# A change to a kernel

A Trainium2 kernel in raw Bass. Each change is traced through the code before it is run; then its result is given, and at the end why.

## The kernel

This version passes the check below.

~~~python
import concourse.bass as bass
from concourse import mybir
from contextlib import ExitStack
F32 = mybir.dt.float32
F32R = mybir.dt.float32r
BF16 = mybir.dt.bfloat16
I32 = mybir.dt.int32
ALU = mybir.AluOpType
ACT = mybir.ActivationFunctionType
AX = mybir.AxisListType
P = 128
LANES = 2
HALF_STEPS = 2
QUAD_STEPS = 2 * HALF_STEPS
COLS = HALF_STEPS * LANES * P
HOLD = 2.0 ** 100
def gru_kernel(nc, item_his, seq_lens, embedding, gate_kernel, gate_bias, cand_kernel, cand_bias, out):
    B, T = item_his.shape
    N_ITEMS, D = embedding.shape
    H = cand_bias.shape[0]
    GROUPS = B // P
    assert GROUPS == 4 and H == P and 2 * D == P
    STEPS = 2 * T + 4 * QUAD_STEPS
    MASK_BLOCKS = -(-STEPS // P)
    REC = T + 2
    MAX_TURN = T // QUAD_STEPS + 1
    MAX_QUADS = MAX_TURN + T // QUAD_STEPS
    TURN_BITS = MAX_TURN.bit_length()
    QUAD_SHIFT = QUAD_STEPS.bit_length() - 1
    COPY_BITS = 4
    EARLY = 3 * HALF_STEPS
    assert EARLY <= 2 * QUAD_STEPS
    TURN_BLOCKS = -(-(MAX_QUADS + 2) // P)
    sorted_dram = nc.dram_tensor("sorted_dram", [B, REC], I32, kind="Internal").ap()
    ended_dram = nc.dram_tensor("ended_dram", [MASK_BLOCKS * P, LANES * P], BF16, kind="Internal").ap()
    turn_dram = nc.dram_tensor("turn_dram", [TURN_BLOCKS * P, LANES * P], I32, kind="Internal").ap()
    ctx = ExitStack()
    with ctx:
        def sb(name, shape, dt):
            return ctx.enter_context(nc.sbuf_tensor(name, shape, dt))
        def pb(name):
            return ctx.enter_context(nc.psum_tensor(name, [P, COLS], F32))
        def sem(name):
            return ctx.enter_context(nc.semaphore(name))
        len_row_i = sb("len_row_i", [P, B], I32)
        key_row = sb("key_row", [P, B], F32)
        number_row = sb("number_row", [P, B], F32)
        records = sb("records", [P, GROUPS, REC], I32)
        wrap = sb("wrap", [P, GROUPS, T], F32)
        number_col = sb("number_col", [P, GROUPS], F32)
        key_col = sb("key_col", [P, GROUPS], F32)
        above = sb("above", [P, B], F32)
        rank_f = sb("rank_f", [P, GROUPS], F32)
        ranked = sb("ranked", [P, GROUPS, REC], I32)
        items = sb("items", [P, LANES, STEPS], I32)
        shifted = sb("shifted", [P, LANES, STEPS], I32)
        early_items = sb("early_items", [P, LANES, EARLY], I32)
        turns_first = sb("turns_first", [P, LANES], I32)
        turn_col = sb("turn_col", [P, LANES], I32)
        turn_col_1 = sb("turn_col_1", [P, LANES], I32)
        turn_col_f = sb("turn_col_f", [P, LANES], F32)
        turn_bits = sb("turn_bits", [P, TURN_BITS, LANES], I32)
        before_turn = sb("before_turn", [P, LANES, T], I32)
        upper = sb("upper", [P, GROUPS], F32)
        place_f = sb("place_f", [P, GROUPS], F32)
        place_i = sb("place_i", [P, GROUPS], I32)
        to_place = sb("to_place", [P, GROUPS, B], F32)
        len_wide = sb("len_wide", [P, GROUPS, P], F32)
        early_f = sb("early_f", [P, GROUPS, EARLY + 1], F32)
        early = sb("early", [P, GROUPS, EARLY + 1], I32)
        mirror = sb("mirror", [P, GROUPS], F32)
        len_f = sb("len_f", [P, GROUPS], F32)
        ones = sb("ones", [P, P], F32)
        zeros = sb("zeros", [P, P], F32)
        ident = sb("ident", [P, P], F32)
        len_row = sb("len_row", [P, GROUPS, P], F32)
        len_up = sb("len_up", [P, GROUPS, P], I32)
        quad_row = sb("quad_row", [P, GROUPS, P], I32)
        turn_step = sb("turn_step", [P, LANES, P], F32)
        column_quads = sb("column_quads", [P, LANES, P], F32)
        most = sb("most", [P, 1], F32)
        counts = sb("counts", [P, 1], I32)
        second_end = sb("second_end", [P, LANES, P], F32)
        step_col = sb("step_col", [P, MASK_BLOCKS], F32)
        first_over = [sb(f"first_over{i}", [P, LANES, P], F32) for i in range(2)]
        past_turn = [sb(f"past_turn{i}", [P, LANES, P], F32) for i in range(2)]
        second_on = [sb(f"second_on{i}", [P, LANES, P], F32) for i in range(2)]
        ended = sb("ended", [P, MASK_BLOCKS, LANES * P], BF16)
        turns = sb("turns", [P, TURN_BLOCKS, LANES * P], I32)
        w_x = sb("w_x", [P, 3 * H], F32)
        w_x_hi = sb("w_x_hi", [P, 3 * H], F32R)
        w_x_lo = sb("w_x_lo", [P, 3 * H], F32R)
        w_h = sb("w_h", [P, 3 * H], F32)
        bias_row = sb("bias_row", [1, 3 * H], F32)
        bias_rest = sb("bias_rest", [1, 2, 3 * H], F32)
        bias_part = sb("bias_part", [1, 4, 3 * H], BF16)
        bias_w = sb("bias_w", [4, 3 * H], BF16)
        turn_now = sb("turn_now", [P, LANES, P], I32)
        item_now = [sb(f"item_now{j}", [P, 4], I32) for j in range(2)]
        x_raw = [sb(f"x_raw{j}", [P, 4, D], F32) for j in range(2)]
        x_split = [sb(f"x_split{j}", [P, 4, 2, D], F32) for j in range(2)]
        x_parts = [sb(f"x_parts{j}", [P, COLS], F32R) for j in range(2)]
        aux = [sb(f"aux{j}", [4, COLS], BF16) for j in range(2)]
        h = [sb(f"h{l}", [P, P], F32) for l in range(LANES)]
        r_gate = [sb(f"r_gate{l}", [P, P], F32) for l in range(LANES)]
        u_gate = [sb(f"u_gate{l}", [P, P], F32) for l in range(LANES)]
        rh = [sb(f"rh{l}", [P, P], F32) for l in range(LANES)]
        fresh = [sb(f"fresh{l}", [P, P], F32) for l in range(LANES)]
        kept = [sb(f"kept{l}", [P, P], F32) for l in range(LANES)]
        cand = [sb(f"cand{l}", [P, P], F32) for l in range(LANES)]
        first_final = [sb(f"first_final{l}", [P, P], F32) for l in range(LANES)]
        final_rows = sb("final_rows", [P, GROUPS, H], F32)
        RC = [[pb(f"RC{l}{j}") for j in range(2)] for l in range(LANES)]
        U = [pb(f"U{l}") for l in range(LANES)]
        xT = [pb(f"xT{j}") for j in range(2)]
        s_in_len = sem("in_len")
        s_in_his = sem("in_his")
        s_in_w = sem("in_w")
        s_in_bias = sem("in_bias")
        s_bias_rows = sem("bias_rows")
        s_const = sem("const")
        s_pool = sem("pool_chain")
        s_dve = sem("dve_chain")
        s_w_hi = sem("w_x_hi_ready")
        s_w_lo = sem("w_x_lo_ready")
        s_bias = sem("bias_parts_ready")
        s_ends = sem("ends_ready")
        s_cleared = sem("first_final_cleared")
        s_ended_rest = sem("ended_rest_ready")
        s_rank = sem("rank_ready")
        s_scattered = sem("scattered")
        s_ranked = sem("ranked_landed")
        s_to_place = sem("to_place_ready")
        s_lens = sem("lens_spread")
        s_counts = sem("counts_ready")
        s_early = sem("early_items_ready")
        s_items = sem("items_ready")
        s_ended = sem("ended_ready")
        s_ended_out = sem("ended_stored")
        s_aux = sem("aux_ready")
        s_item_now = sem("item_now_ready")
        s_item_seen = sem("item_now_seen")
        s_x = [sem(f"x_landed{j}") for j in range(2)]
        s_end = [sem(f"ended_landed{j}") for j in range(2)]
        s_xT = sem("xT_ready")
        s_hi = sem("hi_ready")
        s_lo = sem("lo_ready")
        s_parts = sem("x_parts_ready")
        s_xu = sem("x_update_done")
        s_h = [sem(f"h_ready{l}") for l in range(LANES)]
        s_rpre = [sem(f"r_pre{l}") for l in range(LANES)]
        s_upre = [sem(f"u_pre{l}") for l in range(LANES)]
        s_cpre = [sem(f"c_pre{l}") for l in range(LANES)]
        s_r = [sem(f"r_gate{l}") for l in range(LANES)]
        s_u = [sem(f"u_gate{l}") for l in range(LANES)]
        s_c = [sem(f"c_ready{l}") for l in range(LANES)]
        s_rh = [sem(f"rh_ready{l}") for l in range(LANES)]
        s_kept = [sem(f"kept_ready{l}") for l in range(LANES)]
        s_fresh = [sem(f"fresh_ready{l}") for l in range(LANES)]
        s_zeroed = sem("turned_zeroed")
        s_turns = sem("turns_ready")
        s_turns_out = sem("turns_stored")
        s_turn = sem("turn_landed")
        s_turn_seen = sem("turn_seen")
        s_final = sem("final_transposed")
        s_rows = sem("final_rows_ready")
        s_act = sem("act_table")
        s_out = sem("out_stored")
        s_loads_over = sem("loads_over")
        block = ctx.enter_context(nc.Block())
        def pair(lane):
            return slice(lane * HALF_STEPS * P, (lane + 1) * HALF_STEPS * P)
        def r_col(step):
            return slice(step * P, (step + 1) * P)
        def c_col(step):
            return r_col(HALF_STEPS + step)
        def quads(eng):
            eng.wait_ge(s_counts, 1)
            return eng.value_load(counts[0:1, 0:1], min_val=1, max_val=MAX_QUADS)
        def ended_block(eng, i, link, blk):
            now = step_col[:, blk:blk + 1]
            firsts = slice(0, LANES)
            eng.tensor_scalar(first_over[i][:, :, :], len_row[:, firsts, :], now, None, ALU.is_le)
            link(eng.tensor_scalar(past_turn[i][:, :, :], turn_step[:, :, :], now, None, ALU.is_le))
            link(eng.tensor_tensor(second_on[i][:, :, :], past_turn[i][:, :, :], first_over[i][:, :, :], ALU.subtract))
            link(eng.tensor_scalar(past_turn[i][:, :, :], second_end[:, :, :], now, None, ALU.is_le))
            return eng.tensor_tensor(ended[:, blk, :].rearrange("p (l b) -> p l b", l=LANES),
                                     past_turn[i][:, :, :], second_on[i][:, :, :], ALU.subtract)
        @block.sync
        def _(sp):
            lens_1 = seq_lens.rearrange("(o b) -> o b", o=1)
            sp.dma_start(len_row_i[:, :], lens_1.to_broadcast([P, B])).then_inc(s_in_len, 16)
            sp.dma_start(records[:, :, T], seq_lens.rearrange("(p g) -> p g", g=GROUPS),
                         allow_slow_non_contiguous=True).then_inc(s_in_len, 16)
            sp.dma_start(records[:, :, 0:T], item_his.rearrange("(p g) t -> p g t", g=GROUPS)).then_inc(s_in_his, 16)
            for half in range(2):
                rows = slice(half * D, half * D + D)
                sp.dma_start(w_x[rows, 0:2 * H], gate_kernel[0:D, :]).then_inc(s_in_w, 16)
                sp.dma_start(w_x[rows, 2 * H:3 * H], cand_kernel[0:D, :]).then_inc(s_in_w, 16)
            sp.dma_start(w_h[:, 0:2 * H], gate_kernel[D:D + H, :]).then_inc(s_in_w, 16)
            sp.dma_start(w_h[:, 2 * H:3 * H], cand_kernel[D:D + H, :]).then_inc(s_in_w, 16)
            sp.dma_start(bias_row[:, 0:2 * H], gate_bias.rearrange("(o b) -> o b", o=1)).then_inc(s_in_bias, 16)
            sp.dma_start(bias_row[:, 2 * H:3 * H], cand_bias.rearrange("(o b) -> o b", o=1)).then_inc(s_in_bias, 16)
            sp.wait_ge(s_scattered, 16 * GROUPS)
            sp.dma_start(ranked[:, :, :], sorted_dram.rearrange("(g p) c -> p g c", p=P)).then_inc(s_ranked, 16)
            sp.wait_ge(s_bias, 1)
            for row in range(4):
                sp.dma_start(bias_w[row:row + 1, :], bias_part[0:1, row, :]).then_inc(s_bias_rows, 16)
            def store_ended(blk):
                sp.dma_start(ended_dram[blk * P:(blk + 1) * P, :], ended[:, blk, :]).then_inc(s_ended_out, 16)
            def store_turns(blk):
                sp.wait_ge(s_turns, blk + 1)
                sp.dma_start(turn_dram[blk * P:(blk + 1) * P, :], turns[:, blk, :]).then_inc(s_turns_out, 16)
            def load_turn(quad):
                row = turn_dram[bass.ds(quad, 1), :]
                sp.dma_start(turn_now[:, :, :].rearrange("p l b -> p (l b)"),
                             row.to_broadcast([P, LANES * P])).then_inc(s_turn, 16)
            def load_ended(j, first_step):
                rows = ended_dram[bass.ds(first_step, HALF_STEPS), :].rearrange("s (l b) -> l s b", l=LANES)
                sp.dma_start(aux[j][3:4, :].rearrange("o (l s b) -> o l s b", l=LANES, b=P),
                             rows.unsqueeze(0)).then_inc(s_end[j], 16)
            sp.wait_ge(s_ended, 1)
            store_ended(0)
            store_turns(0)
            sp.wait_ge(s_aux, 1)
            sp.wait_ge(s_ended_out, 16)
            load_ended(0, 0)
            load_ended(1, HALF_STEPS)
            sp.wait_ge(s_turns_out, 16)
            load_turn(1)
            for blk in range(1, TURN_BLOCKS):
                store_turns(blk)
            for blk in range(1, MASK_BLOCKS):
                sp.wait_ge(s_ended_rest, blk)
                store_ended(blk)
            n = quads(sp)
            sp.wait_ge(s_ended_out, 16 * MASK_BLOCKS)
            sp.wait_ge(s_turns_out, 16 * TURN_BLOCKS)
            with sp.Fori(0, n) as q:
                for j in range(2):
                    sp.wait_ge(s_xu, 2 * q + j + 1)
                    load_ended(j, q * QUAD_STEPS + QUAD_STEPS + j * HALF_STEPS)
                sp.wait_ge(s_zeroed, q + 1)
                load_turn(q + 2)
            sp.wait_ge(s_end[0], 16 * n + 16)
            sp.wait_ge(s_end[1], 16 * n + 16)
            sp.wait_ge(s_turn, 16 * n + 16)
            sp.sem_inc(s_loads_over, 1)
        @block.gpsimd
        def _(pool):
            nc.gpsimd.iota(number_row[:, :], pattern=[[1, B]], base=0, channel_multiplier=0,
                           allow_small_or_imprecise_dtypes=True).then_inc(s_const, 1)
            nc.gpsimd.iota(number_col[:, :], pattern=[[1, GROUPS]], base=0, channel_multiplier=GROUPS,
                           allow_small_or_imprecise_dtypes=True).then_inc(s_const, 1)
            nc.gpsimd.iota(records[:, :, T + 1], pattern=[[1, GROUPS]], base=0,
                           channel_multiplier=GROUPS).then_inc(s_const, 1)
            chain = [0]
            def link(ins):
                chain[0] += 1
                ins.then_inc(s_pool, 1)
                pool.wait_ge(s_pool, chain[0])
            link(nc.gpsimd.memset(ident[:, :], 0.0))
            nc.gpsimd.affine_select(out=ident[:, :], in_=ident[:, :], compare_op=ALU.not_equal, fill=1.0,
                                    base=0, pattern=[[-1, P]], channel_multiplier=1).then_inc(s_const, 1)
            nc.gpsimd.memset(zeros[:, :], 0.0)
            nc.gpsimd.memset(ones[:, :], 1.0).then_inc(s_const, 1)
            nc.gpsimd.iota(step_col[:, :], pattern=[[P, MASK_BLOCKS]], base=0, channel_multiplier=1,
                           allow_small_or_imprecise_dtypes=True).then_inc(s_const, 1)
            for j in range(2):
                last = nc.gpsimd.memset(aux[j][:, :], 1.0)
            last.then_inc(s_aux, 1)
            nc.gpsimd.memset(items[:, :, :].rearrange("p l s -> p (l s)"), 0)
            nc.gpsimd.memset(shifted[:, :, :].rearrange("p l s -> p (l s)"), 0).then_inc(s_const, 1)
            link(nc.gpsimd.memset(bias_part[0:1, 3, :], 0.0))
            link(nc.gpsimd.memset(bias_part[0:1, 3, H:2 * H], HOLD))
            for l in range(LANES):
                nc.gpsimd.memset(h[l][:, :], 0.0).then_inc(s_h[l], 1)
                last = nc.gpsimd.memset(first_final[l][:, :], 0.0)
            last.then_inc(s_cleared, 1)
            for g in range(GROUPS):
                pool.wait_ge(s_rank, g + 1)
                pool.indirect_dma_start(sorted_dram[:, :], bass.IndirectOffsetOnAxis(place_i[:, g:g + 1], 0),
                                        records[:, g, :], None).then_inc(s_scattered, 16)
            def gather(j, k, table, first_step):
                now = nc.gpsimd.tensor_copy(item_now[j][:, :].rearrange("p (l s) -> p l s", l=LANES),
                                            table[:, :, bass.ds(first_step, HALF_STEPS)])
                now.then_inc(s_item_now, 1)
                pool.wait_ge(s_item_now, k + 1)
                pool.sem_inc(s_item_seen, 1)
                for c in range(4):
                    pool.indirect_dma_start(x_raw[j][:, c, :], None, embedding[:, :],
                                            bass.IndirectOffsetOnAxis(item_now[j][:, c:c + 1], 0)).then_inc(s_x[j], 16)
            pool.wait_ge(s_in_bias, 32)
            link(nc.gpsimd.tensor_copy(bias_part[0:1, 0, :], bias_row[:, :]))
            link(nc.gpsimd.tensor_tensor(bias_rest[:, 0, :], bias_row[:, :], bias_part[0:1, 0, :], ALU.subtract))
            link(nc.gpsimd.tensor_copy(bias_part[0:1, 1, :], bias_rest[:, 0, :]))
            link(nc.gpsimd.tensor_tensor(bias_rest[:, 1, :], bias_rest[:, 0, :], bias_part[0:1, 1, :], ALU.subtract))
            nc.gpsimd.tensor_copy(bias_part[0:1, 2, :], bias_rest[:, 1, :]).then_inc(s_bias, 1)
            pool.wait_ge(s_early, 1)
            gather(0, 0, early_items, 0)
            gather(1, 1, early_items, HALF_STEPS)
            pool.wait_ge(s_lo, 1)
            gather(0, 2, early_items, 2 * HALF_STEPS)
            pool.wait_ge(s_ends, 1)
            for blk in range(1, MASK_BLOCKS):
                ended_block(nc.gpsimd, 1, link, blk).then_inc(s_ended_rest, 1)
                pool.wait_ge(s_ended_rest, blk)
            n = quads(pool)
            pool.wait_ge(s_items, 1)
            with pool.Fori(0, n) as q:
                for j in range(2):
                    pool.wait_ge(s_lo, 2 * q + j + 2)
                    gather(1 - j, 2 * q + j + 3, items, q * QUAD_STEPS + (j + 3) * HALF_STEPS)
            for g in range(GROUPS):
                pool.wait_ge(s_rows, g + 1)
                pool.indirect_dma_start(out[:, :], bass.IndirectOffsetOnAxis(ranked[:, g, T + 1:T + 2], 0),
                                        final_rows[:, g, :], None).then_inc(s_out, 16)
            pool.wait_ge(s_out, 16 * GROUPS)
        @block.tensor
        def _(pe):
            for g in range(GROUPS):
                pe.wait_ge(s_to_place, g + 1)
                last = nc.tensor.matmul(xT[1][:, :], len_wide[:, g, :], to_place[:, g, :],
                                        start=g == 0, stop=g == GROUPS - 1)
            last.then_inc(s_lens, 1)
            for to in range(GROUPS):
                cols = slice(to * (EARLY + 1), (to + 1) * (EARLY + 1))
                for g in range(GROUPS):
                    last = nc.tensor.matmul(xT[0][:, cols], to_place[:, g, to * P:(to + 1) * P], early_f[:, g, :],
                                            start=to + g == 0, stop=True, skip_group_check=True)
            last.then_inc(s_lens, 1)
            pe.wait_ge(s_bias_rows, 64)
            pe.wait_ge(s_w_lo, 1)
            n = quads(pe)
            def transposes(j, lane):
                for c in range(lane * HALF_STEPS, (lane + 1) * HALF_STEPS):
                    rows = x_split[j][:, c, :, :].rearrange("b t d -> b (t d)")
                    last = nc.tensor.transpose(xT[j][:, c * P:(c + 1) * P], rows, ident[:, :])
                return last
            def x_side(out_cols, gate, lane, j, start):
                w = slice(gate * H, (gate + 1) * H)
                nc.tensor.matmul(out_cols, w_x_hi[:, w], x_parts[j][:, pair(lane)], start=start, stop=False,
                                 skip_group_check=True)
                nc.tensor.matmul(out_cols, w_x_lo[:, w], x_parts[j][:, pair(lane)], start=False, stop=False,
                                 skip_group_check=True)
                return nc.tensor.matmul(out_cols, bias_w[:, w], aux[j][:, pair(lane)], start=False, stop=False,
                                        skip_group_check=True)
            def x_reset(j, lane):
                return x_side(RC[lane][j][:, 0:HALF_STEPS * P], 0, lane, j, True)
            def x_candidate(j, lane):
                return x_side(RC[lane][j][:, HALF_STEPS * P:], 2, lane, j, False)
            def x_update(j, lane):
                return x_side(U[lane][:, 0:HALF_STEPS * P], 1, lane, j, True)
            def x_wait(j, k, ended_landed):
                pe.wait_ge(s_parts, LANES * k + LANES)
                pe.wait_ge(s_end[j], ended_landed)
            def recur(out_cols, gate, operand):
                w = slice(gate * H, (gate + 1) * H)
                return nc.tensor.matmul(out_cols, w_h[:, w], operand, start=False, stop=True, skip_group_check=True)
            def reset(j, step, lane, s):
                pe.wait_ge(s_h[lane], s + 1)
                recur(RC[lane][j][:, r_col(step)], 0, h[lane][:, :]).then_inc(s_rpre[lane], 1)
            def update(step, lane):
                recur(U[lane][:, r_col(step)], 1, h[lane][:, :]).then_inc(s_upre[lane], 1)
            def candidate(j, step, lane, s):
                pe.wait_ge(s_rh[lane], s + 1)
                recur(RC[lane][j][:, c_col(step)], 2, rh[lane][:, :]).then_inc(s_cpre[lane], 1)
            for k in range(2):
                pe.wait_ge(s_lo, k + 1)
                transposes(k, 0)
                transposes(k, 1).then_inc(s_xT, 1)
            x_wait(0, 0, 16)
            for l in range(LANES):
                x_reset(0, l)
                x_candidate(0, l)
            reset(0, 0, 0, 0)
            with pe.Fori(0, n) as q:
                for j in range(2):
                    i = 1 - j
                    k = 2 * q + j
                    s = q * QUAD_STEPS + j * HALF_STEPS
                    x_update(j, 0)
                    update(0, 0)
                    candidate(j, 0, 0, s)
                    x_wait(i, k + 1, (q + j + 1) * 16)
                    x_reset(i, 0)
                    reset(j, 0, 1, s)
                    x_update(j, 1).then_inc(s_xu, 1)
                    update(0, 1)
                    pe.wait_ge(s_lo, k + 3)
                    transposes(j, 0)
                    reset(j, 1, 0, s + 1)
                    candidate(j, 0, 1, s)
                    update(1, 0)
                    transposes(j, 1).then_inc(s_xT, 1)
                    x_reset(i, 1)
                    candidate(j, 1, 0, s + 1)
                    x_candidate(i, 0)
                    reset(j, 1, 1, s + 1)
                    update(1, 1)
                    x_candidate(i, 1)
                    reset(i, 0, 0, s + 2)
                    candidate(j, 1, 1, s + 1)
            for l in range(LANES):
                pe.wait_ge(s_h[l], n * QUAD_STEPS + 1)
            pe.wait_ge(s_parts, LANES * (2 * n + 2))
            for g, state in enumerate((first_final[0], first_final[1], h[0], h[1])):
                nc.tensor.transpose(xT[1][:, g * P:(g + 1) * P], state[:, :], ident[:, :]).then_inc(s_final, 1)
        @block.scalar
        def _(act):
            def high_part(j, k, landed, transposed):
                act.wait_ge(s_x[j], landed)
                act.wait_ge(s_xT, transposed)
                nc.scalar.copy(x_split[j][:, :, 0, :].bitcast(F32R), x_raw[j][:, :, :]).then_inc(s_hi, 1)
            def operand(j, lane, k):
                act.wait_ge(s_xT, k + 1)
                nc.scalar.copy(x_parts[j][:, pair(lane)], xT[j][:, pair(lane)]).then_inc(s_parts, 1)
            def reset(j, step, lane, s):
                act.wait_ge(s_rpre[lane], s + 1)
                nc.scalar.activation(r_gate[lane][:, :], RC[lane][j][:, r_col(step)], ACT.Sigmoid).then_inc(s_r[lane], 1)
            def update(step, lane, s):
                act.wait_ge(s_upre[lane], s + 1)
                nc.scalar.activation(u_gate[lane][:, :], U[lane][:, r_col(step)], ACT.Sigmoid).then_inc(s_u[lane], 1)
            def candidate(j, step, lane, s):
                act.wait_ge(s_cpre[lane], s + 1)
                nc.scalar.activation(cand[lane][:, :], RC[lane][j][:, c_col(step)], ACT.Tanh).then_inc(s_c[lane], 1)
            act.wait_ge(s_const, 5)
            nc.scalar.activation(r_gate[0][:, 0:1], ones[:, 0:1], ACT.Sigmoid).then_inc(s_act, 1)
            act.wait_ge(s_in_w, 96)
            nc.scalar.copy(w_x_hi[:, :], w_x[:, :]).then_inc(s_w_hi, 1)
            n = quads(act)
            high_part(0, 0, 64, 0)
            high_part(1, 1, 64, 0)
            high_part(0, 2, 128, 1)
            for k in range(2):
                for lane in range(LANES):
                    operand(k, lane, k)
            reset(0, 0, 0, 0)
            with act.Fori(0, n) as q:
                for j in range(2):
                    i = 1 - j
                    k = 2 * q + j
                    s = q * QUAD_STEPS + j * HALF_STEPS
                    update(0, 0, s)
                    candidate(j, 0, 0, s)
                    high_part(i, k + 3, (q + j + 2) * 64, k + 2)
                    reset(j, 0, 1, s)
                    update(0, 1, s)
                    reset(j, 1, 0, s + 1)
                    candidate(j, 0, 1, s)
                    update(1, 0, s + 1)
                    operand(j, 0, k + 2)
                    candidate(j, 1, 0, s + 1)
                    operand(j, 1, k + 2)
                    reset(j, 1, 1, s + 1)
                    update(1, 1, s + 1)
                    reset(i, 0, 0, s + 2)
                    candidate(j, 1, 1, s + 1)
        @block.vector
        def _(dve):
            chain = [0]
            def link(ins):
                chain[0] += 1
                ins.then_inc(s_dve, 1)
                dve.wait_ge(s_dve, chain[0])
            dve.wait_ge(s_in_len, 32)
            dve.wait_ge(s_const, 3)
            top = float(T)
            for g_len, g_num, key in ((len_row_i[:, :], number_row[:, :], key_row[:, :]),
                                      (records[:, :, T], number_col[:, :], key_col[:, :])):
                link(nc.vector.tensor_scalar(key, g_len, top, 0.0, ALU.min, ALU.max))
                if g_len.shape[1] == GROUPS:
                    link(nc.vector.tensor_copy(early_f[:, :, EARLY], key))
                link(nc.vector.scalar_tensor_tensor(key, key, float(B), g_num, ALU.mult, ALU.subtract))
            for g in range(GROUPS):
                link(nc.vector.tensor_scalar(above[:, :], key_row[:, :], key_col[:, g:g + 1], None, ALU.is_gt,
                                             ALU.add, accum_out=rank_f[:, g:g + 1]))
            link(nc.vector.tensor_scalar(upper[:, :], rank_f[:, :], float(B // 2), None, ALU.is_ge))
            link(nc.vector.tensor_scalar(mirror[:, :], rank_f[:, :], -2.0, float(B + B // 2 - 1), ALU.mult, ALU.add))
            link(nc.vector.tensor_tensor(mirror[:, :], mirror[:, :], upper[:, :], ALU.mult))
            nc.vector.tensor_tensor(place_i[:, :], rank_f[:, :], mirror[:, :], ALU.add)
            nc.vector.tensor_tensor(place_f[:, :], rank_f[:, :], mirror[:, :], ALU.add)
            dve.wait_ge(s_in_his, 16)
            for g in range(GROUPS):
                his = records[:, g, 0:T]
                link(nc.vector.tensor_scalar(wrap[:, g, :], his, 0.0, float(N_ITEMS), ALU.is_lt, ALU.mult))
                link(nc.vector.tensor_tensor(wrap[:, g, :], wrap[:, g, :], his, ALU.add))
                nc.vector.tensor_scalar(his, wrap[:, g, :], 0.0, float(N_ITEMS - 1), ALU.max,
                                        ALU.min).then_inc(s_rank, 1)
            dve.wait_ge(s_rank, GROUPS)
            dve.wait_ge(s_const, 6)
            nc.vector.tensor_copy(early_f[:, :, 0:EARLY], records[:, :, 0:EARLY])
            for g in range(GROUPS):
                nc.vector.tensor_scalar(len_wide[:, g, :], ones[:, :], early_f[:, g, EARLY:EARLY + 1], None, ALU.mult)
                nc.vector.tensor_scalar(to_place[:, g, :], number_row[:, :], place_f[:, g:g + 1], None,
                                        ALU.is_equal).then_inc(s_to_place, 1)
            dve.wait_ge(s_w_hi, 1)
            nc.vector.tensor_tensor(w_x_lo[:, :], w_x[:, :], w_x_hi[:, :].bitcast(F32),
                                    ALU.subtract).then_inc(s_w_lo, 1)
            dve.wait_ge(s_lens, 1)
            first, second = slice(0, LANES), slice(LANES, 2 * LANES)
            spread = xT[1][:, :].rearrange("p (g b) -> p g b", g=GROUPS)
            nc.vector.tensor_scalar(len_up[:, first, :], spread[:, first, :], float(QUAD_STEPS), None, ALU.add)
            nc.vector.tensor_scalar(len_up[:, second, :], spread[:, second, :], float(QUAD_STEPS - 1), None, ALU.add)
            link(nc.vector.tensor_copy(len_row[:, :, :], spread))
            dve.wait_ge(s_lens, 2)
            link(nc.vector.tensor_copy(early[:, :, :], xT[0][:, 0:GROUPS * (EARLY + 1)].rearrange(
                "p (g c) -> p g c", g=GROUPS)))
            nc.vector.tensor_copy(early_items[:, :, :], early[:, first, 0:EARLY])
            link(nc.vector.tensor_scalar(turn_col_1[:, :], early[:, first, EARLY], QUAD_SHIFT, None,
                                         ALU.logical_shift_right))
            nc.vector.tensor_scalar(turn_col[:, :], turn_col_1[:, :], 1.0, None, ALU.add)
            link(nc.vector.tensor_scalar(turns_first[:, :], turn_col_1[:, :], 0.0, None, ALU.is_equal))
            nc.vector.copy_predicated(early_items[:, :, QUAD_STEPS:],
                                      turns_first[:, :].unsqueeze(2).to_broadcast([P, LANES, EARLY - QUAD_STEPS]),
                                      early[:, second, 0:EARLY - QUAD_STEPS]).then_inc(s_early, 1)
            for k in range(TURN_BITS):
                nc.vector.tensor_scalar(turn_bits[:, k, :], turn_col[:, :], k, 1,
                                        ALU.logical_shift_right, ALU.bitwise_and)
            link(nc.vector.tensor_scalar(turn_col_f[:, :], turn_col[:, :], float(QUAD_STEPS), None, ALU.mult))
            for l in range(LANES):
                link(nc.vector.tensor_scalar(before_turn[:, l, :], number_row[:, 0:T], turn_col_f[:, l:l + 1], None, ALU.is_lt))
            link(nc.vector.tensor_scalar(quad_row[:, :, :], len_up[:, :, :], QUAD_SHIFT, None, ALU.logical_shift_right))
            turn_row = quad_row[:, first, :]
            nc.vector.tensor_scalar(turn_step[:, :, :], turn_row, float(QUAD_STEPS), None, ALU.mult)
            link(nc.vector.tensor_tensor(column_quads[:, :, :], turn_row, quad_row[:, second, :], ALU.add))
            link(nc.vector.reduce_max(most[:, :], column_quads[:, :, :], AX.XY))
            nc.vector.tensor_copy(counts[:, :], most[:, :]).then_inc(s_counts, 1)
            nc.vector.tensor_tensor(second_end[:, :, :], len_row[:, second, :], turn_step[:, :, :],
                                    ALU.add).then_inc(s_ends, 1)
            dve.wait_ge(s_ends, 1)
            def turns_block(blk):
                nc.vector.tensor_scalar(turns[:, blk, :].rearrange("p (l b) -> p l b", l=LANES), turn_row,
                                        step_col[:, blk:blk + 1], None, ALU.is_equal).then_inc(s_turns, 1)
            def low_part(j, k):
                dve.wait_ge(s_hi, k + 1)
                nc.vector.tensor_tensor(x_split[j][:, :, 1, :], x_raw[j][:, :, :], x_split[j][:, :, 0, :],
                                        ALU.subtract).then_inc(s_lo, 1)
            ended_block(nc.vector, 0, link, 0).then_inc(s_ended, 1)
            for blk in range(TURN_BLOCKS):
                turns_block(blk)
            dve.wait_ge(s_ranked, 16)
            dve.wait_ge(s_const, 7)
            src, reach = ranked[:, second, 0:T], T
            for k in range(TURN_BITS):
                shift = QUAD_STEPS << k
                bit = turn_bits[:, k, :].unsqueeze(2)
                if k < COPY_BITS:
                    dst = items if k % 2 == (COPY_BITS - 1) % 2 else shifted
                    link(nc.vector.tensor_copy(dst[:, :, 0:reach], src[:, :, 0:reach]))
                    link(nc.vector.copy_predicated(dst[:, :, shift:shift + reach], bit.to_broadcast([P, LANES, reach]),
                                                   src[:, :, 0:reach]))
                    src = dst
                else:
                    to = min(STEPS, reach + shift)
                    while to > shift:
                        begin = max(shift, (to - 1) // shift * shift)
                        link(nc.vector.copy_predicated(items[:, :, begin:to], bit.to_broadcast([P, LANES, to - begin]),
                                                       items[:, :, begin - shift:to - shift]))
                        to = begin
                reach = min(STEPS, reach + shift)
                if k == 1:
                    low_part(0, 0)
                if k == COPY_BITS:
                    low_part(1, 1)
            nc.vector.copy_predicated(items[:, :, 0:T], before_turn[:, :, :], ranked[:, first, 0:T]).then_inc(s_items, 1)
            dve.wait_ge(s_cleared, 1)
            def reset(lane, s):
                dve.wait_ge(s_r[lane], s + 1)
                nc.vector.tensor_tensor(rh[lane][:, :], r_gate[lane][:, :], h[lane][:, :],
                                        ALU.mult).then_inc(s_rh[lane], 1)
            def keep(lane, s):
                dve.wait_ge(s_u[lane], s + 1)
                nc.vector.tensor_tensor(kept[lane][:, :], u_gate[lane][:, :], h[lane][:, :],
                                        ALU.mult).then_inc(s_kept[lane], 1)
            def turn(lane, s):
                dve.wait_ge(s_h[lane], s + 1)
                dve.wait_ge(s_kept[lane], s + 1)
                dve.sem_inc(s_turn_seen, 1)
                nc.vector.copy_predicated(first_final[lane][:, :], turn_now[:, lane, :], h[lane][:, :])
                return nc.vector.copy_predicated(kept[lane][:, :], turn_now[:, lane, :], zeros[:, :])
            def blend(lane, s):
                dve.wait_ge(s_c[lane], s + 1)
                nc.vector.scalar_tensor_tensor(fresh[lane][:, :], u_gate[lane][:, :], 1.0, cand[lane][:, :],
                                               ALU.subtract, ALU.mult).then_inc(s_fresh[lane], 1)
            def new_state(lane, s):
                dve.wait_ge(s_fresh[lane], s + 1)
                nc.vector.tensor_tensor(h[lane][:, :], kept[lane][:, :], fresh[lane][:, :],
                                        ALU.subtract).then_inc(s_h[lane], 1)
            n = quads(dve)
            low_part(0, 2)
            reset(0, 0)
            with dve.Fori(0, n) as q:
                for j in range(2):
                    for step in range(HALF_STEPS):
                        s = q * QUAD_STEPS + j * HALF_STEPS + step
                        last = j == 1 and step == HALF_STEPS - 1
                        keep(0, s)
                        if last:
                            dve.wait_ge(s_turn, 16 * q + 16)
                            turn(0, s)
                        blend(0, s)
                        new_state(0, s)
                        reset(1, s)
                        keep(1, s)
                        if last:
                            turn(1, s).then_inc(s_zeroed, 1)
                        if j != step:
                            low_part(1 - j, 2 * q + j + 3)
                        reset(0, s + 1)
                        blend(1, s)
                        new_state(1, s)
            dve.wait_ge(s_final, GROUPS)
            for g in range(GROUPS):
                nc.vector.tensor_copy(final_rows[:, g, :], xT[1][:, g * P:(g + 1) * P]).then_inc(s_rows, 1)
_INS = ["r_item_his", "r_seq_lens", "L0_rec_embedding", "L0_rec_gate_kernel", "L0_rec_gate_bias",
        "L0_rec_cand_kernel", "L0_rec_cand_bias"]
def kernel(**inputs):
    import numpy as _np
    import concourse.bacc as _bacc
    from concourse import mybir as _mybir
    from concourse.bass_utils import run_bass_kernel_spmd as _run
    nc = _bacc.Bacc("TRN2", target_bir_lowering=False, num_devices=1)
    arrays, args = {}, []
    for name in _INS:
        a = _np.ascontiguousarray(inputs[name])
        arrays[f"in_{name}_dram"] = a
        args.append(nc.dram_tensor(f"in_{name}_dram", a.shape, _mybir.dt.from_np(a.dtype), kind="ExternalInput").ap())
    shape = (inputs["r_item_his"].shape[0], inputs["L0_rec_cand_bias"].shape[0])
    args.append(nc.dram_tensor("out_0_dram", shape, _mybir.dt.float32, kind="ExternalOutput").ap())
    gru_kernel(nc, *args)
    r = _run(nc, [arrays], core_ids=[0])
    return r.results[0]["out_0_dram"]
~~~

## The check

Each version is built for the chip and then run in the instruction-level simulator with its race detector on. The run must end, and the outputs must be finite and agree with the reference within bounds. A version can fail by a data race, a semaphore race, a deadlock, NaN or inf, wrong values, a read of memory that it has not written, or a refusal by the build. The simulator fills memory that was never written with NaN and refuses most reads of bytes that still belong to an earlier tile.

## Change 1, to the kernel above

~~~diff
--- before.py
+++ after.py
@@ -64,9 +64,12 @@
         upper = sb("upper", [P, GROUPS], F32)
         place_f = sb("place_f", [P, GROUPS], F32)
         place_i = sb("place_i", [P, GROUPS], I32)
-        to_place = sb("to_place", [P, GROUPS, B], F32)
-        len_wide = sb("len_wide", [P, GROUPS, P], F32)
+        to_place = sb("to_place", [P, GROUPS, B], BF16)
+        len_wide = sb("len_wide", [P, GROUPS, P], BF16)
         early_f = sb("early_f", [P, GROUPS, EARLY + 1], F32)
+        early_rest = sb("early_rest", [P, GROUPS, EARLY + 1], F32)
+        early_part = sb("early_part", [P, GROUPS, 3, EARLY + 1], BF16)
+        early_sum = sb("early_sum", [P, GROUPS, 3, EARLY + 1], F32)
         early = sb("early", [P, GROUPS, EARLY + 1], I32)
         mirror = sb("mirror", [P, GROUPS], F32)
         len_f = sb("len_f", [P, GROUPS], F32)
@@ -82,9 +85,8 @@
         counts = sb("counts", [P, 1], I32)
         second_end = sb("second_end", [P, LANES, P], F32)
         step_col = sb("step_col", [P, MASK_BLOCKS], F32)
-        first_over = [sb(f"first_over{i}", [P, LANES, P], F32) for i in range(2)]
-        past_turn = [sb(f"past_turn{i}", [P, LANES, P], F32) for i in range(2)]
-        second_on = [sb(f"second_on{i}", [P, LANES, P], F32) for i in range(2)]
+        first_over = sb("first_over", [P, MASK_BLOCKS, LANES * P], F32)
+        second_on = sb("second_on", [P, MASK_BLOCKS, LANES * P], F32)
         ended = sb("ended", [P, MASK_BLOCKS, LANES * P], BF16)
         turns = sb("turns", [P, TURN_BLOCKS, LANES * P], I32)
         w_x = sb("w_x", [P, 3 * H], F32)
@@ -126,13 +128,13 @@
         s_bias = sem("bias_parts_ready")
         s_ends = sem("ends_ready")
         s_cleared = sem("first_final_cleared")
-        s_ended_rest = sem("ended_rest_ready")
         s_rank = sem("rank_ready")
         s_scattered = sem("scattered")
         s_ranked = sem("ranked_landed")
         s_to_place = sem("to_place_ready")
         s_lens = sem("lens_spread")
         s_counts = sem("counts_ready")
+        s_early_parts = sem("early_parts_ready")
         s_early = sem("early_items_ready")
         s_items = sem("items_ready")
         s_ended = sem("ended_ready")
@@ -177,15 +179,6 @@
         def quads(eng):
             eng.wait_ge(s_counts, 1)
             return eng.value_load(counts[0:1, 0:1], min_val=1, max_val=MAX_QUADS)
-        def ended_block(eng, i, link, blk):
-            now = step_col[:, blk:blk + 1]
-            firsts = slice(0, LANES)
-            eng.tensor_scalar(first_over[i][:, :, :], len_row[:, firsts, :], now, None, ALU.is_le)
-            link(eng.tensor_scalar(past_turn[i][:, :, :], turn_step[:, :, :], now, None, ALU.is_le))
-            link(eng.tensor_tensor(second_on[i][:, :, :], past_turn[i][:, :, :], first_over[i][:, :, :], ALU.subtract))
-            link(eng.tensor_scalar(past_turn[i][:, :, :], second_end[:, :, :], now, None, ALU.is_le))
-            return eng.tensor_tensor(ended[:, blk, :].rearrange("p (l b) -> p l b", l=LANES),
-                                     past_turn[i][:, :, :], second_on[i][:, :, :], ALU.subtract)
         @block.sync
         def _(sp):
             lens_1 = seq_lens.rearrange("(o b) -> o b", o=1)
@@ -231,7 +224,7 @@
             for blk in range(1, TURN_BLOCKS):
                 store_turns(blk)
             for blk in range(1, MASK_BLOCKS):
-                sp.wait_ge(s_ended_rest, blk)
+                sp.wait_ge(s_ended, blk + 1)
                 store_ended(blk)
             n = quads(sp)
             sp.wait_ge(s_ended_out, 16 * MASK_BLOCKS)
@@ -301,10 +294,6 @@
             gather(1, 1, early_items, HALF_STEPS)
             pool.wait_ge(s_lo, 1)
             gather(0, 2, early_items, 2 * HALF_STEPS)
-            pool.wait_ge(s_ends, 1)
-            for blk in range(1, MASK_BLOCKS):
-                ended_block(nc.gpsimd, 1, link, blk).then_inc(s_ended_rest, 1)
-                pool.wait_ge(s_ended_rest, blk)
             n = quads(pool)
             pool.wait_ge(s_items, 1)
             with pool.Fori(0, n) as q:
@@ -324,9 +313,11 @@
                                         start=g == 0, stop=g == GROUPS - 1)
             last.then_inc(s_lens, 1)
             for to in range(GROUPS):
-                cols = slice(to * (EARLY + 1), (to + 1) * (EARLY + 1))
+                cols = slice(to * 3 * (EARLY + 1), (to + 1) * 3 * (EARLY + 1))
+                if to == 0:
+                    pe.wait_ge(s_early_parts, 1)
                 for g in range(GROUPS):
-                    last = nc.tensor.matmul(xT[0][:, cols], to_place[:, g, to * P:(to + 1) * P], early_f[:, g, :],
+                    last = nc.tensor.matmul(xT[0][:, cols], to_place[:, g, to * P:(to + 1) * P], early_part[:, g, :, :].rearrange("p t c -> p (t c)"),
                                             start=to + g == 0, stop=True, skip_group_check=True)
             last.then_inc(s_lens, 1)
             pe.wait_ge(s_bias_rows, 64)
@@ -494,6 +485,11 @@
                 nc.vector.tensor_scalar(len_wide[:, g, :], ones[:, :], early_f[:, g, EARLY:EARLY + 1], None, ALU.mult)
                 nc.vector.tensor_scalar(to_place[:, g, :], number_row[:, :], place_f[:, g:g + 1], None,
                                         ALU.is_equal).then_inc(s_to_place, 1)
+            link(nc.vector.tensor_copy(early_part[:, :, 0, :], early_f[:, :, :]))
+            link(nc.vector.tensor_tensor(early_rest[:, :, :], early_f[:, :, :], early_part[:, :, 0, :], ALU.subtract))
+            link(nc.vector.tensor_copy(early_part[:, :, 1, :], early_rest[:, :, :]))
+            nc.vector.tensor_tensor(early_part[:, :, 2, :], early_rest[:, :, :], early_part[:, :, 1, :],
+                                    ALU.subtract).then_inc(s_early_parts, 1)
             dve.wait_ge(s_w_hi, 1)
             nc.vector.tensor_tensor(w_x_lo[:, :], w_x[:, :], w_x_hi[:, :].bitcast(F32),
                                     ALU.subtract).then_inc(s_w_lo, 1)
@@ -504,8 +500,10 @@
             nc.vector.tensor_scalar(len_up[:, second, :], spread[:, second, :], float(QUAD_STEPS - 1), None, ALU.add)
             link(nc.vector.tensor_copy(len_row[:, :, :], spread))
             dve.wait_ge(s_lens, 2)
-            link(nc.vector.tensor_copy(early[:, :, :], xT[0][:, 0:GROUPS * (EARLY + 1)].rearrange(
-                "p (g c) -> p g c", g=GROUPS)))
+            link(nc.vector.tensor_copy(early_sum[:, :, :, :], xT[0][:, 0:GROUPS * 3 * (EARLY + 1)].rearrange(
+                "p (g t c) -> p g t c", g=GROUPS, t=3)))
+            link(nc.vector.tensor_tensor(early_rest[:, :, :], early_sum[:, :, 1, :], early_sum[:, :, 2, :], ALU.add))
+            link(nc.vector.tensor_tensor(early[:, :, :], early_rest[:, :, :], early_sum[:, :, 0, :], ALU.add))
             nc.vector.tensor_copy(early_items[:, :, :], early[:, first, 0:EARLY])
             link(nc.vector.tensor_scalar(turn_col_1[:, :], early[:, first, EARLY], QUAD_SHIFT, None,
                                          ALU.logical_shift_right))
@@ -529,6 +527,23 @@
             nc.vector.tensor_tensor(second_end[:, :, :], len_row[:, second, :], turn_step[:, :, :],
                                     ALU.add).then_inc(s_ends, 1)
             dve.wait_ge(s_ends, 1)
+            def ended_blocks(begin, end):
+                for stage in range(3):
+                    for blk in range(begin, end):
+                        now = step_col[:, blk:blk + 1]
+                        over, on = first_over[:, blk, :], second_on[:, blk, :]
+                        if stage == 0:
+                            last = nc.vector.tensor_scalar(over, len_row[:, first, :].rearrange("p l b -> p (l b)"),
+                                                           now, None, ALU.is_le)
+                        elif stage == 1:
+                            last = nc.vector.scalar_tensor_tensor(on, turn_step[:, :, :].rearrange("p l b -> p (l b)"),
+                                                                  now, over, ALU.is_le, ALU.subtract)
+                        else:
+                            nc.vector.scalar_tensor_tensor(ended[:, blk, :],
+                                                           second_end[:, :, :].rearrange("p l b -> p (l b)"),
+                                                           now, on, ALU.is_le, ALU.subtract).then_inc(s_ended, 1)
+                    if stage < 2:
+                        link(last)
             def turns_block(blk):
                 nc.vector.tensor_scalar(turns[:, blk, :].rearrange("p (l b) -> p l b", l=LANES), turn_row,
                                         step_col[:, blk:blk + 1], None, ALU.is_equal).then_inc(s_turns, 1)
@@ -536,9 +551,10 @@
                 dve.wait_ge(s_hi, k + 1)
                 nc.vector.tensor_tensor(x_split[j][:, :, 1, :], x_raw[j][:, :, :], x_split[j][:, :, 0, :],
                                         ALU.subtract).then_inc(s_lo, 1)
-            ended_block(nc.vector, 0, link, 0).then_inc(s_ended, 1)
+            ended_blocks(0, 1)
             for blk in range(TURN_BLOCKS):
                 turns_block(blk)
+            ended_blocks(1, MASK_BLOCKS)
             dve.wait_ge(s_ranked, 16)
             dve.wait_ge(s_const, 7)
             src, reach = ranked[:, second, 0:T], T
~~~

### Trace

1. Hunks in order.
 - `to_place` and `len_wide` become BF16. `early_rest` (F32), `early_part` (BF16, three parts) and `early_sum` (F32) are new.
 - `first_over` and `second_on` become one tensor each with a slice per block; `past_turn` is gone.
 - `s_ended_rest` is removed and `s_early_parts` added; the shared `ended_block` is removed.
 - SP waits `s_ended >= blk + 1` for the later blocks.
 - Pool loses its wait on `s_ends` and its mask loop.
 - PE's second spreading matmul takes `early_part`, 21 columns per group, after `s_early_parts`.
 - DVE forms the three parts, then sums the three spread parts from PSUM.
 - DVE runs `ended_blocks(0, 1)` and `ended_blocks(1, MASK_BLOCKS)`.

2. BF16 operands. `to_place` holds 0 or 1, exact. `len_wide` holds a clamped length up to T; bf16 carries 8 significant bits, so integers up to 256 are exact. T is not printed; with T at most 256 nothing is lost. Both operands of each matmul are now BF16: `len_wide` with `to_place`, and `to_place` with `early_part`. Accumulation is fp32 in PSUM, so no precision rule is touched.

3. Three-part split. Part 0 is bf16(x), the rest is x − part 0, part 1 is bf16(rest), part 2 is rest − part 1. For an integer below 2^24, three pieces of 8 bits hold the value. Each is moved by a one-hot matmul. Summing part 1 + part 2 and then part 0 gives x again, and the int32 output is an exact integer. Values close.

4. PSUM shape. EARLY is 6, so EARLY + 1 = 7 and each group has 21 columns: 0:21, 21:42, 42:63, 63:84. The total of 84 is below 512. `start` is true only at `to + g == 0`. The Trainium skill's PSUM page says a first matmul clears bits over the whole bank, so later groups' first matmuls overwrite and then accumulate on disjoint columns. The view `p (g t c) -> p g t c` matches group, part, column. The DVE copy has one PSUM input, and `early_sum` is SBUF, so the following adds have no PSUM input.

5. Reads of `early_part` by PE. The increment of `s_early_parts` sits on the write of part 2; parts 0 and 1 were written by linked instructions, already waited for. PE waits before `to == 0`, so all three parts are complete. The wait precedes every use.

6. Reads on DVE while forming the parts. Part 0 is read by the first subtraction after a link; `early_rest` is read by the copy of part 1 after a link; part 1 is read by the last subtraction after a link. What about `early_f`, the very first source? Its column EARLY was written by a linked `tensor_copy(early_f[:, :, EARLY], key)`. Columns 0:6 are written by
 `nc.vector.tensor_copy(early_f[:, :, 0:EARLY], records[:, :, 0:EARLY])`,
 which carries no increment and no link.

7. Following that write forward. The loop over g issues `len_wide` and `to_place`, eight instructions; the `to_place` ones do `then_inc(s_to_place, 1)`. DVE itself never waits on `s_to_place`; only PE does. Next comes `link(nc.vector.tensor_copy(early_part[:, :, 0, :], early_f[:, :, :]))`. A link waits after its instruction, not before. The last waits before it are `dve.wait_ge(s_rank, GROUPS)` and `dve.wait_ge(s_const, 6)`, both ahead of the unlinked write. `dve.wait_ge(s_w_hi, 1)` is below the new block.

8. Did the earlier version need that wait? There only PE read columns 0:6, after `s_to_place >= 4`, and that increment belongs to a later DVE instruction; `len_wide` reads only column EARLY. The change moves the first reader of columns 0:6 onto DVE, with no semaphore between. The skill's Vector page says that DRAIN does not make a same-engine read-after-write safe and that the compiler treats one as needing a semaphore. It also reports that one intervening DVE op removed the stale read on the chip, so the eight ops between make wrong bytes unlikely. They supply no semaphore ordering, though. The remaining code waits at every DVE read-after-write: `s_rank` before `records`, `s_ends` before `second_end`, links elsewhere. This pair therefore stands as unordered accesses to `early_f`, bytes of columns 0:6 in every group.

9. Other DVE reads. `early_sum` is linked before the add; `early_rest` is linked before the next add. Reusing `early_rest` as the sum overwrites bytes last read by the part 2 subtraction. That read finished before `s_early_parts`, which PE awaited before the matmuls behind `s_lens >= 2`. Ordered.

10. `ended_blocks`. Stage 0 writes `over` for all blocks and links the last; stage 1 reads `over`; stage 2 reads `on` after another link. DVE is strict FIFO, and the link on the last instruction covers the earlier ones in the stage. `len_row` and `turn_step` precede links, `second_end` is followed by the wait on `s_ends`, and `step_col` is covered by `s_const >= 6`. Arithmetic: (second_end ≤ now) − ((turn_step ≤ now) − over), the same as before. Each block has its own slice, so no slot is overwritten.

11. Semaphores and progress. `s_ended` rises by one per block on DVE alone; SP waits 1, then 2 and so on. Pool drops only work that nothing else awaited under those names. PE's wait on `s_early_parts` needs DVE instructions that wait only for DVE links, so no cycle appears. `gather` still waits for `s_early`, which now comes after the sums, without feedback.

12. Space. The two conversions save 4 KiB and 1 KiB per partition; the removed temporaries save 6 KiB, and the new slices cost 2 KiB per block. Growth is small.

13. Weighing. Values, shapes and progress hold. The one open place is the read of `early_f[:, :, 0:EARLY]` by the first split copy, with no wait since its unlinked write. It is met on every schedule, before the loop. The only relief is the distance of eight instructions, which a detector that tracks semaphores would not count. A data race on `early_f` is the forecast.

Verdict before the run: it fails with a data race (chance of passing: 22 in 100).

### Result

The version failed with a data race.

~~~text
RaceCondition: Single-core race (core 0)
READ(early_f) without proper synchronization with prior op WRITE(early_f) which is DVE instruction #27, but this READ is only synchronized with DVE instructions through #26.
Prior Instruction I-742 : DVE TensorCopy wait:S[const]>=6 out=[dt.float32@early_f_set:[[28, 128], [7, 4], [1, 6]]] in=[dt.int32@records_set:[[1032, 128], [258, 4], [1, 6]]] 
Current Instruction I-751 : DVE TensorCopy out=[dt.bfloat16@early_part_set:[[84, 128], [21, 4], [1, 7]]] in=[dt.float32@early_f_set:[[28, 128], [1, 28]]]  update:S[dve_chain]++1
~~~

## Trying a fix

Steps 6 to 8 of the trace found this. Prior I-742, DVE #27, is the unlinked write of columns 0:6; current I-751 is the part 0 copy, ordered only through #26. A link on the write supplies the missing wait before every later DVE reader.

~~~diff
--- before.py
+++ after.py
@@ -481,5 +481,5 @@
             dve.wait_ge(s_rank, GROUPS)
             dve.wait_ge(s_const, 6)
-            nc.vector.tensor_copy(early_f[:, :, 0:EARLY], records[:, :, 0:EARLY])
+            link(nc.vector.tensor_copy(early_f[:, :, 0:EARLY], records[:, :, 0:EARLY]))
             for g in range(GROUPS):
                 nc.vector.tensor_scalar(len_wide[:, g, :], ones[:, :], early_f[:, g, EARLY:EARLY + 1], None, ALU.mult)
~~~

The link makes DVE wait for the write before the first split copy and the subtraction read `early_f`. `chain` grows with it, so later link counts stay right, and only DVE uses `s_dve`. No tensor is added. With T = 256 from the 258-word record, bf16 lengths stay exact. The remaining risk is a second race hidden behind the first, in the spread sums or `ended_blocks`; the links and semaphore waits there appear complete. Chance of passing: 90 in 100.

The patched version passed the check.

The run confirms that the link orders the pair, and no second fault shows in the simulator; the patched version was not run on a chip. The patch cures the fault and keeps the whole change. It gives up letting the `len_wide` and `to_place` loop issue behind the unfinished copy. `dve.wait_ge(s_to_place, GROUPS)` just before the first split copy would also order the pair, at the reader, since those increments belong to DVE instructions after the write; it was not run.

## Why change 1 failed

The check asks for a wait or an explicit drain between a write and a later read of its bytes on the same engine, and the message shows a pair with neither; the Trainium skill's Vector page says that AWS's compiler also treats such a pair as needing a semaphore. In the passing kernel PE alone read these columns, behind `s_to_place`.

On a chip (not run), the Vector page measured that one intervening DVE op removes the stale read, and eight stand between. Harm is therefore unlikely, and it is mainly the checker that objects.

The trace in hindsight. Steps 6 to 8 decided it, and they hold but for "links elsewhere" in step 8: in the loop, for example, `turn` waits on `s_kept` and `new_state` on `s_fresh`, which are not links.

Step 11 is false in "Pool drops only work that nothing else awaited": in the passing kernel SP ran `sp.wait_ge(s_ended_rest, blk)`. The change replaces that with `sp.wait_ge(s_ended, blk + 1)`, which DVE meets, so no hang follows.

Step 2 left T open; at T = 256 the lengths are exact in bf16. The pass of the patched version closes the doubts over values, PSUM shape and progress in the simulator. The trace named no second fault, and none showed.

Step 12 is false in "Growth is small". At T = 256, STEPS is 528 and MASK_BLOCKS is 5, so the slices cost 10 KiB per partition and the three `early_` tensors 616 bytes, against 11 KiB saved: the use of SBUF falls slightly. The verdict did not rest on it.

To carry over. When a change makes an engine read bytes that only another engine read before, look for a wait on the reading engine, ahead of the new read, that covers the write, even where the same engine wrote them. Without such a wait, an increment awaited only by the other engine, or a link placed on the reader, does not order the pair.
